# A change to a kernel

A Trainium2 kernel in raw Bass for eight cores. Each change is traced through the code before it is run; then its result is given, and at the end why.

## The inputs

From the reference program:

~~~python
kernel_name = 'mk_adaln_d1_jaxref_2048_075c8a'
~~~

The reference program's inputs, by name, type and shape, before any split over the cores:

~~~text
L0_attn_x: float32 [4, 2048, 2048]
L0_attn_wq: float32 [2048, 2048]
L0_attn_wk: float32 [2048, 2048]
L0_attn_wv: float32 [2048, 2048]
L0_attn_wo: float32 [2048, 2048]
L0_ffn_w1: float32 [8192, 2048]
L0_ffn_w2: float32 [8192, 2048]
L0_ffn_w3: float32 [2048, 8192]
L0_c: float32 [4, 2048]
L0_wmod: float32 [2048, 12288]
~~~

## The kernel

This version passes the check below. Parts that the changes do not touch are left out, as marked.

~~~python
import math
from contextlib import ExitStack
import numpy as np
import concourse.bass as bass
import concourse.mybir as mybir
from concourse.bass_utils import run_bass_kernel_spmd
F32 = mybir.dt.float32
BF16 = mybir.dt.bfloat16
AF = mybir.ActivationFunctionType
ALU = mybir.AluOpType
AX = mybir.AxisListType
B, T, D, NH, HD = 4, 2048, 2048, 16, 128
DFF = 8192
NKC = D // 128
NFC = DFF // 128
OWN = 1024
NTT = OWN // 128
SCALE_S = 1.0 / math.sqrt(HD)
MAGIC = 12582912.0
MODV = (2, 4, 3, 5)
TWO_PI = 2.0 * math.pi
CW1 = float(np.float32(TWO_PI))
# ... lines 23 to 25 left out
PI_HALF = float(np.float32(math.pi / 2))
PI_HALF_LO = float(np.float64(math.pi / 2) - np.float64(np.float32(math.pi / 2)))
PI_F = float(np.float32(math.pi))
NU = NH * NTT
def unit_items(u):
    h, i = u // 8, u % 8
    if h < 12:
        g = h // 4 + 1
        p = [("K", h + 1, t) for t in range(4)] + [("Q", h + 1, t) for t in range(2)]
        p += [("V", g, 4 * (h % 4) + t) for t in range(4)]
        place = {0: (0, 1), 1: ("a", 2), 2: (3, "m0"), 3: ("a", 4),
                 4: (5, 6), 5: ("a", 7), 6: (8, "m1"), 7: ("a", 9)}[i]
    elif h < 15:
        p = [("K", h + 1, t) for t in range(4)] + [("Q", h + 1, t) for t in range(2)]
        place = {0: (0, None), 1: ("a", 1), 2: (2, "m0"), 3: ("a", None),
                 4: (3, None), 5: ("a", 4), 6: (5, "m1"), 7: ("a", None)}[i]
    else:
        p = []
        place = {0: (None, None), 1: ("a", None), 2: ("m0", None), 3: ("a", None),
                 4: (None, None), 5: ("a", None), 6: ("m1", None), 7: ("a", None)}[i]
    out = []
    for w in place:
        if w is None or (w == "a" and u < 3):
            out.append(None)
        elif w == "a":
            out.append(("AV", (u - 3) // 2, 0))
        elif w == "m0" or w == "m1":
            out.append(("M", 2 * h + (w == "m1"), 0))
        else:
            out.append(p[w])
    return out
ITEMS = []
for tg in range(4):
    ITEMS += [("V", 0, 4 * tg + t) for t in range(4)]
    ITEMS.append(("K", 0, tg))
    if tg < 2:
        ITEMS.append(("Q", 0, tg))
for u in range(NU):
    ITEMS += [it for it in unit_items(u) if it]
ITEMS.append(("AV", 63, 0))
INDEX = {it: n for n, it in enumerate(ITEMS)}
FREED = []
for n, it in enumerate(ITEMS):
    FREED.append((FREED[n - 2] if n >= 2 else 0) + (2 if it[0] in "KQ" else 1))
DONE = {it: n + 1 for it, n in INDEX.items()}
ROPE_ORDER = [n for n, it in enumerate(ITEMS) if it[0] in "KQ"]
ROPED = {ITEMS[n]: m for m, n in enumerate(ROPE_ORDER)}
PIECES = [("k", 0), ("q", 0)]
# ... lines 74 to 77 left out
PIECE = {pc: n for n, pc in enumerate(PIECES)}
def piece_done(n):
    kind, i = PIECES[n]
    return DONE[{"k": ("K", i, 3), "q": ("Q", i, 1), "m": ("M", i // 2, 0)}[kind]]
def build(nc):
    x_d = nc.dram_tensor("x", [T, D], F32, kind="ExternalInput").ap()
    cvec_d = nc.dram_tensor("cvec", [128, NKC], F32, kind="ExternalInput").ap()
    pos_d = nc.dram_tensor("pos", [1, T], F32, kind="ExternalInput").ap()
    wmc_d = nc.dram_tensor("wmc", [8, 128, NKC, 512], F32, kind="ExternalInput").ap()
    wmr_d = nc.dram_tensor("wmr", [D, 4 * D], F32, kind="ExternalInput").ap()
    wq_d = nc.dram_tensor("wq", [NH, 128, NKC, 128], F32, kind="ExternalInput").ap()
    wk_d = nc.dram_tensor("wk", [NH, 128, NKC, 128], F32, kind="ExternalInput").ap()
    wv_d = nc.dram_tensor("wv", [4, 128, NKC, 512], F32, kind="ExternalInput").ap()
    wo_d = nc.dram_tensor("wo", [4, 128, NKC, 512], F32, kind="ExternalInput").ap()
    w1_d = nc.dram_tensor("w1", [NFC, 128, NKC * 128], F32, kind="ExternalInput").ap()
    w2_d = nc.dram_tensor("w2", [NFC, 128, NKC * 128], F32, kind="ExternalInput").ap()
    w3_d = nc.dram_tensor("w3", [4 * 16, 128, 4 * 512], F32, kind="ExternalInput").ap()
    out_d = nc.dram_tensor("out", [OWN, D], F32, kind="ExternalOutput").ap()
    y_d = nc.dram_tensor("yspill", [NH, 128, OWN], BF16, kind="Internal").ap()
    x2_d = nc.dram_tensor("x2spill", [OWN, D], F32, kind="Internal").ap()
    row_d = nc.dram_tensor("modrow", [4, D], F32, kind="Internal").ap()
# ... lines 99 to 103 left out
    def sb(name, shape, dtype, kb):
        return nc.alloc_sbuf_tensor_at(name, shape, dtype, offset=base + int(kb * 1024)).ap()
# ... lines 106 to 114 left out
    cst = sb("cst", [128, 4], F32, 4.09375)
    st = sb("st", [128, 24], F32, 4.125)
    mv = sb("mv", [128, 4], F32, 4.25)
# ... lines 118 to 122 left out
    tk = sb("tk", [128, 16], F32, 4.4375)
# ... lines 124 to 141 left out
    modt = sb("modt", [128, 512], F32, 204)
    mring = sb("mring", [128, 4 * NKC * 512], BF16, 5)
    xrg = sb("xrg", [128, 4 * 2048], F32, 149)
    xh03 = sb("xh03", [128, 4 * 2048], BF16, 97)
    xh45 = sb("xh45", [128, 2 * 2048], BF16, 181)
    ra = sb("ra", [64, 1024], F32, 81)
    rn = sb("rn", [64, 1024], F32, 85)
    rr = sb("rr", [64, 1024], F32, 89)
    rp = sb("rp", [64, 1024], F32, 93)
    ysb = sb("ysb", [128, NH * OWN], BF16, 5)
    wob = [sb("wo0", [128, NKC * 512], BF16, 113), sb("wo1", [128, NKC * 512], BF16, 81),
           sb("wo2", [128, NKC * 512], BF16, 37), sb("wo3", [128, NKC * 512], BF16, 53)]
# ... lines 154 to 177 left out
    PA = nc.alloc_psum_tensor("PA", [128, 2048], F32).ap()
    PB = nc.alloc_psum_tensor("PB", [128, 1024], F32).ap()
    PC = nc.alloc_psum_tensor("PC", [128, 1024], F32).ap()
    stack = ExitStack()
    def sem(name):
        return stack.enter_context(nc.semaphore(name))
    def sems(name, n):
        return [sem("%s%d" % (name, i)) for i in range(n)]
    ld_small, x_ld, mod_ld = sem("ld_small"), sems("x_ld", 4), sems("mod_ld", 4)
# ... lines 187 to 190 left out
    w_ld, x2_ld, out_st = sems("w_ld", 4), sems("x2_ld", 8), sems("out_st", 8)
    v_const, v_rope, v_hl, v_ca = sem("v_const"), sem("v_rope"), sem("v_hl"), sem("v_ca")
    v_bn, v_ag, v_rs, v_xh, v_ln = sem("v_bn"), sem("v_ag"), sem("v_rs"), sem("v_xh"), sem("v_ln")
    g_free = sems("g_free", 2)
    v_rot, v_max, v_bias, v_gate = sem("v_rot"), sem("v_max"), sem("v_bias"), sem("v_gate")
    v_rec, v_norm, v_tc, v_row = sem("v_rec"), sem("v_norm"), sem("v_tc"), sem("v_row")
    v_ws, v_ev, v_x2, v_bn2, v_ag2 = sem("v_ws"), sem("v_ev"), sem("v_x2"), sem("v_bn2"), sem("v_ag2")
# ... lines 198 to 201 left out
    a_rope, a_silu, a_std, a_ln, a_exp = (
        sem("a_rope"), sem("a_silu"), sem("a_std"), sem("a_ln"), sem("a_exp"))
# ... lines 204 to 208 left out
    pe_mod, pe_ln, pe_g, pe_s, pe_t = (
        sem("pe_mod"), sem("pe_ln"), sem("pe_g"), sem("pe_s"), sem("pe_t"))
# ... lines 211 to 213 left out
    def part(t, i, n):
        return t[:, i * n:(i + 1) * n]
    G = [part(PC, 0, 512), part(PC, 1, 512)]
    TB = [part(PB, 0, 512).bitcast(BF16), part(PB, 1, 512).bitcast(BF16)]
    LNB = [part(PA, i, 512).bitcast(BF16) for i in range(4)] + TB
    xh = [part(xh03, i, 2048) for i in range(4)] + [part(xh45, i, 2048) for i in range(2)]
# ... lines 220 to 223 left out
    ACC = [part(PA, i, 512) for i in range(4)] + [part(PB, i, 512) for i in range(2)] + G
# ... lines 225 to 228 left out
    LAST_PROJ = DONE[("Q", 15, 1)]
    mxt, amx, ainv, s3, dd, ms, rs3, m3 = [part(tok8, i, 8) for i in range(8)]
    def freed_for(items):
        need = [0, 0]
        for it in items:
            n = INDEX[it]
            need[n % 2] = max(need[n % 2], FREED[n])
        return need
    def chunk(n):
        return flat[n // 128][(n % 128) * 131072:(n % 128 + 1) * 131072].rearrange(
            "(p n) -> p n", p=128)
    def ring_of(tau, hf):
        return 3 * tau + hf if tau < 128 else 384 + 2 * (tau - 128) + hf
    def sync_program(e):
        e.dma_start(out=cvec[:, 0:NKC], in_=cvec_d[:, :]).then_inc(ld_small, 16)
        e.dma_start(out=tab[:, 0:3], in_=fr_d[:, :]).then_inc(ld_small, 16)
        e.dma_start(out=idf[:, :], in_=eye_d[:, :]).then_inc(ld_small, 16)
        e.dma_start(out=rp[:, :],
                    in_=pos_d[0:1, 0:1024].broadcast_to((64, 1024))).then_inc(ld_small, 16)
        for t in range(4):
            e.dma_start(out=part(xrg, t, 2048),
                        in_=x_d[t * 128:(t + 1) * 128, :]).then_inc(x_ld[t], 16)
        e.wait_ge(v_rope, 12)
        e.dma_start(out=rp[:, :],
                    in_=pos_d[0:1, 1024:2048].broadcast_to((64, 1024))).then_inc(ld_small, 16)
        for t in range(4, 16):
            e.wait_ge(v_xh, t - 3)
            e.dma_start(out=part(xrg, t % 4, 2048),
                        in_=x_d[t * 128:(t + 1) * 128, :]).then_inc(x_ld[t % 4], 16)
        def load_abs(n):
            e.dma_start(out=part(absr, n % 4, 1024), in_=chunk(n)).then_inc(abs_ld[n % 4], 16)
        e.wait_ge(v_xh, 16)
        e.wait_ge(pe_ln, 32)
        for n in range(4):
            load_abs(n)
        for u in range(NU):
# ... lines 265 to 280 left out
            if u == 122:
                e.wait_ge(v_norm, 121)
                e.wait_ge(row_st, 64 * 3)
                e.dma_start(out=gab[:, :],
                            in_=row_d[0:1, :].broadcast_to((128, D))).then_inc(ga_ld, 16)
                e.wait_ge(pe_g, LAST_PROJ)
                e.wait_ge(y_st[0], 16 * 30)
# ... lines 288 to 292 left out
        e.wait_ge(a_abs, 256)
        e.dma_start(out=cbb[:, :], in_=row_d[1:2, :].broadcast_to((128, D))).then_inc(cs_ld, 16)
        e.dma_start(out=sbb[:, :], in_=row_d[2:3, :].broadcast_to((128, D))).then_inc(cs_ld, 16)
        e.dma_start(out=part(xres, 1, 2048), in_=x_d[128:256, :]).then_inc(xr_ld[1], 16)
        for tt in range(NTT):
# ... lines 298 to 305 left out
        def slot_free(n):
            m = n - 4
            if m < 0:
                e.wait_ge(v_cb, 8)
                e.wait_ge(p_sb, 8)
            elif m < 384 and m % 3 == 2:
                e.wait_ge(a_abs, 256 + m // 3 + 1)
            elif m < 384:
                e.wait_ge(v_t, 2 * (m // 3) + m % 3 + 1)
            else:
                e.wait_ge(v_t, 256 + m - 384 + 1)
        def load_tile(tau):
            src = (w1_d, w2_d)[tau % 2][tau // 2] if tau < 128 else w3_d[tau - 128]
            for hf in range(2):
                n = ring_of(tau, hf)
                slot_free(n)
                e.dma_start(out=part(wld, n % 4, 1024),
                            in_=part(src, hf, 1024)).then_inc(w_ld[n % 4], 16)
            if tau < 128:
                n = 3 * tau + 2
                slot_free(n)
                e.dma_start(out=part(wld, n % 4, 1024),
                            in_=chunk(256 + tau)).then_inc(w_ld[n % 4], 16)
# ... lines 329 to 331 left out
        e.wait_ge(row_st, 64 * 4)
        e.dma_start(out=gbb[:, :], in_=row_d[3:4, :].broadcast_to((128, D))).then_inc(gb_ld, 16)
        def load_x2(m):
            dgq, tt = m // 8, m % 8
            e.dma_start(out=xo[tt][:, :],
                        in_=x2_d[tt * 128:(tt + 1) * 128, dgq * 512:(dgq + 1) * 512]).then_inc(
                x2_ld[tt], 16)
        def store_out(m):
            dgq, tt = m // 8, m % 8
            e.wait_ge(v_out, m + 1)
            e.dma_start(out=out_d[tt * 128:(tt + 1) * 128, dgq * 512:(dgq + 1) * 512],
                        in_=xo[tt][:, :]).then_inc(out_st[tt], 16)
# ... lines 344 to 359 left out
        for tt in range(8):
            e.wait_ge(out_st[tt], 16 * 4)
    def gpsimd_program(e):
        for m in range(8):
            if m >= 4:
                e.wait_ge(pe_mod, m - 3)
            e.dma_start(out=part(mring, m % 4, NKC * 512),
                        in_=wmc_d[m].rearrange("p k n -> p (k n)")).then_inc(mod_ld[m % 4], 16)
        def load_piece(n):
            kind, i = PIECES[n]
            if n >= 5:
                e.wait_ge(pe_g, piece_done(n - 5))
            if kind == "m":
                v, kc = MODV[i // 16] - 2, i % 16
                src = wmr_d[kc * 128:(kc + 1) * 128, v * D:(v + 1) * D]
            else:
                src = (wk_d if kind == "k" else wq_d)[i].rearrange("p k n -> p (k n)")
            e.dma_start(out=part(wrg, n % 5, 2048), in_=src).then_inc(wr_ld[n % 5], 16)
        def load_wv(g):
            if g:
                e.wait_ge(pe_g, DONE[("V", g - 1, 15)])
            e.dma_start(out=wvb[:, :], in_=wv_d[g].rearrange("p k n -> p (k n)")).then_inc(wv_ld, 16)
        def load_wo(c):
            e.dma_start(out=wob[c][:, :],
                        in_=wo_d[c].rearrange("p k n -> p (k n)")).then_inc(wo_ld[c], 16)
        load_wv(0)
        load_piece(0)
        load_piece(1)
        n = 2
        for h in range(NH):
            if h < 15:
                load_piece(n)
                load_piece(n + 1)
                n += 2
            if h % 4 == 0 and h < 12:
                load_wv(h // 4 + 1)
            if h == 13:
                e.wait_ge(pe_g, DONE[("AV", 47, 0)])
                load_wo(0)
                load_wo(1)
            for j in range(4):
                load_piece(n)
                n += 1
        e.wait_ge(pe_g, LAST_PROJ)
        load_wo(2)
        load_wo(3)
        e.wait_ge(cs_ld, 32)
        for tt in range(NTT):
            e.wait_ge(v_cb, tt + 1)
            e.tensor_tensor(out=h2b[tt % 2][:, :], in0=h2b[tt % 2][:, :], in1=sbb[:, :],
                            op=ALU.add).then_inc(p_sb)
        e.wait_ge(v_q, NTT)
        e.memset(sqacc[:, :], 0.0).then_inc(p_init)
        e.wait_ge(p_init, 1)
        for f in range(NFC):
            e.wait_ge(a_sqh, f + 1)
            if f:
                e.wait_ge(p_sq, f)
            e.tensor_tensor(out=sqacc[:, :], in0=sqacc[:, :], in1=ubuf[:, :],
                            op=ALU.add).then_inc(p_sq)
    def vector_program(e):
        e.memset(cst[:, 0:1], 1e-5)
# ... lines 422 to 430 left out
                        op=ALU.subtract).then_inc(v_hl)
        e.tensor_copy(out=smat.rearrange("p (k t) -> p k t", t=32),
                      in_=hl2[:, :, 0:1].broadcast_to((128, NKC, 32))).then_inc(v_hl)
        e.wait_ge(ld_small, 64)
        e.tensor_copy(out=idb[:, :], in_=idf[:, :]).then_inc(v_hl)
        e.wait_ge(a_rope, 6)
        for q in range(4):
            n, tb = 11 * q, q % 2
            if q == 2:
                e.wait_ge(ld_small, 80)
            if q:
                e.wait_ge(v_rope, n)
            e.tensor_scalar_mul(out=ra[:, :], in0=rp[:, :],
                                scalar1=tab[:, 6 + tb:7 + tb]).then_inc(v_rope)
            e.wait_ge(v_rope, n + 1)
            e.tensor_scalar(out=rn[:, :], in0=ra[:, :], scalar1=R2PI, scalar2=MAGIC,
                            op0=ALU.mult, op1=ALU.add).then_inc(v_rope)
            e.wait_ge(v_rope, n + 2)
            e.tensor_scalar_add(out=rn[:, :], in0=rn[:, :], scalar1=-MAGIC).then_inc(v_rope)
            if q:
                e.wait_ge(a_rope, 6 + q)
            e.wait_ge(v_rope, n + 3)
            e.scalar_tensor_tensor(out=rr[:, :], in0=rn[:, :], scalar=-CW1, in1=ra[:, :],
                                   op0=ALU.mult, op1=ALU.add).then_inc(v_rope)
            for i, cw in enumerate((CW2, CW3)):
                e.wait_ge(v_rope, n + 4 + i)
                e.scalar_tensor_tensor(out=rr[:, :], in0=rn[:, :], scalar=-cw, in1=rr[:, :],
                                       op0=ALU.mult, op1=ALU.add).then_inc(v_rope)
            e.wait_ge(v_rope, n + 6)
            if tb == 0:
                e.tensor_scalar_add(out=rr[:, :], in0=rr[:, :], scalar1=PI_HALF).then_inc(v_rope)
                e.wait_ge(v_rope, n + 7)
                e.tensor_scalar_add(out=rr[:, :], in0=rr[:, :], scalar1=PI_HALF_LO).then_inc(v_rope)
            else:
                e.tensor_scalar(out=ra[:, :], in0=rr[:, :], scalar1=-PI_F, scalar2=CW1,
                                op0=ALU.is_lt, op1=ALU.mult).then_inc(v_rope)
                e.wait_ge(v_rope, n + 7)
                e.tensor_tensor(out=rr[:, :], in0=rr[:, :], in1=ra[:, :], op=ALU.add).then_inc(v_rope)
            e.wait_ge(v_rope, n + 8)
            e.tensor_scalar(out=ra[:, :], in0=rr[:, :], scalar1=PI_F, scalar2=-CW1,
                            op0=ALU.is_gt, op1=ALU.mult).then_inc(v_rope)
            e.wait_ge(v_rope, n + 9)
            e.tensor_tensor(out=rr[:, :], in0=rr[:, :], in1=ra[:, :], op=ALU.add).then_inc(v_rope)
            e.wait_ge(v_rope, n + 10)
            e.tensor_scalar(out=rr[:, :], in0=rr[:, :], scalar1=-PI_F, scalar2=PI_F,
                            op0=ALU.max, op1=ALU.min).then_inc(v_rope)
        def ln_evict(m):
            tg, kp = m // 8, m % 8
            e.wait_ge(pe_ln, m + 1)
            for kc in (2 * kp, 2 * kp + 1):
                e.tensor_scalar(out=h_sb[:, kc * T + tg * 512:kc * T + (tg + 1) * 512],
                                in0=part(LNB[m % 6], kc % 2, 512), scalar1=modc[:, kc:kc + 1],
                                scalar2=modc[:, 16 + kc:17 + kc], op0=ALU.mult,
                                op1=ALU.add).then_inc(v_ln)
        def ln_stats(t):
            xt = part(xrg, t % 4, 2048)
            e.wait_ge(x_ld[t % 4], 16 * (t // 4 + 1))
            if t:
                e.wait_ge(v_ag, t)
            for c in range(4):
                i = e.bn_stats(out=st[:, c * 6:(c + 1) * 6], in_=part(xt, c, 512))
            i.then_inc(v_bn)
            e.wait_ge(v_bn, t + 1)
            e.bn_aggr(out=mv[:, 0:2], in_=st[:, :]).then_inc(v_ag)
            e.wait_ge(a_std, t + 1)
            if t:
                e.wait_ge(v_xh, t)
            e.reciprocal(out=mv[:, 3:4], in_=mv[:, 2:3]).then_inc(v_rs)
            e.wait_ge(v_rs, 2 * t + 1)
            e.tensor_scalar(out=tk[:, 0:1], in0=mv[:, 0:1], scalar1=mv[:, 3:4], scalar2=-1.0,
                            op0=ALU.mult, op1=ALU.mult).then_inc(v_rs)
            if t >= 6:
                e.wait_ge(pe_ln, 8 * ((t - 6) // 4 + 1))
            e.wait_ge(v_rs, 2 * t + 2)
            e.tensor_scalar(out=xh[t % 6], in0=xt, scalar1=mv[:, 3:4], scalar2=tk[:, 0:1],
                            op0=ALU.mult, op1=ALU.add).then_inc(v_xh)
        def rotate(kind, h, t):
            n = INDEX[(kind, h, t)]
            m = ROPED[(kind, h, t)]
            ps = G[n % 2]
            cs = slice(t * 512, (t + 1) * 512)
            dst = part(ksb, h % 2, T) if kind == "K" else part(qsb, h % 2, OWN)
            e.wait_ge(pe_g, n + 1)
            if m:
                b = ROPE_ORDER[m - 1]
                e.wait_ge(g_free[b % 2], FREED[b])
            e.tensor_tensor(out=rt1[:, :], in0=ps[0:64, :], in1=cosT[:, cs],
                            op=ALU.mult).then_inc(v_rot)
            e.tensor_tensor(out=rt2[0:32, :], in0=ps[32:64, :], in1=sinT[32:64, cs],
                            op=ALU.mult).then_inc(v_rot)
            e.tensor_tensor(out=rt2[32:64, :], in0=ps[0:32, :], in1=sinT[0:32, cs],
                            op=ALU.mult).then_inc(v_rot)
            e.wait_ge(v_rot, 3 * m + 3)
            e.tensor_tensor(out=dst[0:64, cs], in0=rt1[:, :], in1=rt2[:, :],
                            op=ALU.add).then_inc(g_free[n % 2])
        for t in range(4):
            ln_stats(t)
        e.wait_ge(pe_mod, 8)
        e.tensor_reduce(out=modc[:, :], in_=G[0][:, 0:64].rearrange("p (n t) -> p n t", t=2),
                        axis=AX.X, op=ALU.add).then_inc(v_ca)
        e.wait_ge(v_ca, 1)
        e.tensor_scalar_add(out=modc[:, 0:16], in0=modc[:, 0:16], scalar1=1.0).then_inc(v_ca)
        e.wait_ge(v_ca, 2)
        for kp in range(1, 8, 2):
            ln_evict(kp)
        for tg in range(4):
            if tg < 3:
                for t in range(4 * tg + 4, 4 * tg + 8):
                    ln_stats(t)
                for kp in range(1, 8, 2):
                    ln_evict(8 * tg + 8 + kp)
            rotate("K", 0, tg)
            if tg < 2:
                rotate("Q", 0, tg)
        def add_row(i):
            n, v = INDEX[("M", i, 0)], i // 8
            e.wait_ge(pe_g, n + 1)
            if i % 8 == 0:
                if v:
                    e.wait_ge(row_st, 64 * v)
                e.tensor_copy(out=modacc[:, :], in_=G[n % 2]).then_inc(g_free[n % 2])
                return
            before = INDEX[("M", i - 1, 0)]
            e.wait_ge(g_free[before % 2], FREED[before])
            e.tensor_tensor(out=modacc[:, :], in0=G[n % 2], in1=modacc[:, :],
                            op=ALU.add).then_inc(g_free[n % 2])
            if i % 8 == 7:
                e.wait_ge(g_free[n % 2], FREED[n])
                if v == 0 or v == 3:
                    ng = 4 if v else 0
                    e.tensor_scalar(out=modt[:, :], in0=modacc[:, :], scalar1=0.0, scalar2=2.0,
                                    op0=ALU.is_ge, op1=ALU.mult).then_inc(v_gate)
                    e.wait_ge(v_gate, ng + 1)
                    e.tensor_scalar_add(out=modt[:, :], in0=modt[:, :], scalar1=-1.0).then_inc(v_gate)
                    e.wait_ge(v_gate, ng + 2)
                    e.tensor_tensor(out=modacc[:, :], in0=modacc[:, :], in1=modt[:, :],
                                    op=ALU.mult).then_inc(v_gate)
                    e.wait_ge(v_gate, ng + 3)
                    e.tensor_scalar_max(out=modacc[:, :], in0=modacc[:, :],
                                        scalar1=0.25).then_inc(v_gate)
                    e.wait_ge(v_gate, ng + 4)
                    e.tensor_tensor(out=modacc[:, :], in0=modacc[:, :], in1=modt[:, :],
                                    op=ALU.mult).then_inc(v_row)
                else:
                    e.tensor_scalar_add(out=modacc[:, :], in0=modacc[:, :],
                                        scalar1=1.0 if v == 1 else 0.0).then_inc(v_row)
        def unit_evict(it):
            if it and it[0] in "KQ":
                rotate(*it)
            elif it and it[0] == "M":
                add_row(it[1])
        def copy_t(u):
            e.wait_ge(pe_t, 2 * u + 1)
            e.tensor_copy(out=ptr4[:, 0:8, u % 4 * 128:(u % 4 + 1) * 128],
                          in_=TB[0].rearrange("p (k s) -> p k s", k=8)).then_inc(v_tc)
# ... lines 586 to 653 left out
        def quantise(tt):
            e.wait_ge(a_qm, tt + 1)
            e.tensor_scalar_add(out=qtb[tt % 2][:, :], in0=h2b[tt % 2][:, :],
                                scalar1=-MAGIC).then_inc(v_q)
            e.wait_ge(v_tk, 6 * tt + 4)
            if tt:
                e.wait_ge(pe_du, tt)
            e.tensor_scalar_mul(out=dg1[:, :], in0=idf[:, :],
                                scalar1=d1c[:, tt:tt + 1]).then_inc(v_dg)
        def put_du(tt):
            e.wait_ge(pe_du, tt + 1)
            e.tensor_copy(out=part(du1, tt, 128), in_=G[1][:, 0:128]).then_inc(v_du)
# ... lines 666 to 751 left out
        e.reciprocal(out=ainv, in_=amx).then_inc(v_bd)
# ... lines 753 to 762 left out
        def quant3(k3):
            e.tensor_tensor(out=part(qt3, k3 % 2, 1024), in0=part(hff, k3, OWN), in1=sbc[:, :],
                            op=ALU.mult).then_inc(v_qt)
            e.wait_ge(v_qt, k3 + 1)
            e.tensor_scalar(out=part(hff, k3, OWN), in0=part(qt3, k3 % 2, 1024), scalar1=MAGIC,
                            scalar2=MAGIC, op0=ALU.add, op1=ALU.subtract).then_inc(v_q3)
        def out_scale():
            e.tensor_tensor(out=dd, in0=d2c[:, :], in1=d2c[:, :], op=ALU.mult).then_inc(v_bd)
            e.wait_ge(pe_bd, 3)
            e.wait_ge(v_bd, 8)
            e.scalar_tensor_tensor(out=ms, in0=PB[:, 0:8], scalar=1.0 / DFF, in1=dd, op0=ALU.mult,
                                   op1=ALU.mult).then_inc(v_bd)
        def out_scale2():
            e.wait_ge(a_bd, 1)
            e.reciprocal(out=rs3, in_=ms).then_inc(v_bd)
            e.wait_ge(v_bd, 10)
            e.tensor_tensor(out=m3, in0=mxt, in1=rs3, op=ALU.mult).then_inc(v_bd)
            e.wait_ge(v_bd, 11)
            e.tensor_scalar(out=m3, in0=m3, scalar1=1e-5, scalar2=1.0 / 127.0, op0=ALU.max,
                            op1=ALU.mult).then_inc(v_bd)
            e.wait_ge(v_bd, 12)
            e.tensor_scalar_mul(out=m3, in0=m3, scalar1=wsm[:, 2:3]).then_inc(v_bd)
            e.wait_ge(v_bd, 13)
            e.wait_ge(gb_ld, 16)
        def finish(m):
            dgq, tt = m // 8, m % 8
            e.wait_ge(pe_acc, m + 1)
            e.scalar_tensor_tensor(out=part(etmp, m % 2, 512), in0=ACC[tt], scalar=m3[:, tt:tt + 1],
                                   in1=part(gbb, dgq, 512), op0=ALU.mult,
                                   op1=ALU.mult).then_inc(v_acc)
            e.wait_ge(x2_ld[tt], 16 * (dgq + 1))
            e.wait_ge(v_acc, m + 1)
            e.tensor_tensor(out=xo[tt][:, :], in0=xo[tt][:, :], in1=part(etmp, m % 2, 512),
                            op=ALU.add).then_inc(v_out)
        for j in range(64):
            if j < 16:
# ... lines 799 to 809 left out
    def scalar_program(e):
        e.wait_ge(v_const, 1)
        e.activation(out=tab[:, 4:5], in_=tab[:, 3:4], func=AF.Ln).then_inc(a_rope)
        e.wait_ge(ld_small, 64)
        e.wait_ge(a_rope, 1)
        for j in range(2):
            e.activation(out=tab[:, 5 + 2 * j:6 + 2 * j], in_=tab[:, j:j + 1], func=AF.Identity,
                         scale=tab[:, 4:5]).then_inc(a_rope)
        e.wait_ge(a_rope, 3)
        e.activation(out=tab[:, 6:7], in_=tab[:, 5:6], func=AF.Exp, scale=-1.0 / 64.0).then_inc(a_rope)
        e.activation(out=tab[:, 7:8], in_=tab[:, 7:8], func=AF.Exp, scale=-1.0 / 64.0).then_inc(a_rope)
        e.wait_ge(a_rope, 5)
        e.activation(out=tab[:, 7:8], in_=tab[:, 7:8], func=AF.Identity,
                     scale=tab[:, 2:3]).then_inc(a_rope)
        e.activation(out=cvec[:, NKC:2 * NKC], in_=cvec[:, 0:NKC], func=AF.Silu).then_inc(a_silu)
        for q in range(4):
            e.wait_ge(v_rope, 11 * q + 11)
            e.activation(out=(cosT, sinT)[q % 2][:, (q // 2) * 1024:(q // 2 + 1) * 1024],
                         in_=rr[:, :], func=AF.Sin).then_inc(a_rope)
        def ln_std(t):
            e.wait_ge(v_ag, t + 1)
            e.activation(out=mv[:, 2:3], in_=mv[:, 1:2], func=AF.Sqrt,
                         bias=cst[:, 0:1]).then_inc(a_std)
        def ln_evict(m):
            tg, kp = m // 8, m % 8
            e.wait_ge(pe_ln, m + 1)
            for kc in (2 * kp, 2 * kp + 1):
                e.activation(out=h_sb[:, kc * T + tg * 512:kc * T + (tg + 1) * 512],
                             in_=part(LNB[m % 6], kc % 2, 512), func=AF.Identity,
                             scale=modc[:, kc:kc + 1], bias=modc[:, 16 + kc:17 + kc]).then_inc(a_ln)
        def evict(it):
            if it is None or it[0] == "M":
                return
            n = INDEX[it]
            ps = G[n % 2]
            e.wait_ge(pe_g, n + 1)
            if it[0] in "KQ":
                kind, h, t = it
                dst = part(ksb, h % 2, T) if kind == "K" else part(qsb, h % 2, OWN)
                e.activation(out=dst[64:128, t * 512:(t + 1) * 512], in_=ps[64:128, :],
                             func=AF.Identity).then_inc(g_free[n % 2])
            elif it[0] == "V":
                _, g, t = it
                e.activation(out=part(part(vsb, g % 2, NKC * 512), t, 512), in_=ps[:, :],
                             func=AF.Identity).then_inc(g_free[n % 2])
            else:
                p = it[1]
                if p < 60:
                    if p >= 2:
                        e.wait_ge(y_st[p % 2], 16 * (p // 2))
                    dst = part(yst, p % 2, 256)
                else:
                    dst = part(part(ysb, 15, OWN), p - 60, 256)
                e.activation(out=dst, in_=ps[:, 0:256], func=AF.Identity).then_inc(g_free[n % 2])
        for t in range(4):
            ln_std(t)
        e.wait_ge(v_ca, 2)
        for kp in range(0, 8, 2):
            ln_evict(kp)
        for tg in range(4):
            for t in range(4):
                evict(("V", 0, 4 * tg + t))
                if tg < 3:
                    ln_std(4 * tg + 4 + t)
            if tg < 3:
                for kp in range(0, 8, 2):
                    ln_evict(8 * tg + 8 + kp)
            evict(("K", 0, tg))
            if tg < 2:
                evict(("Q", 0, tg))
        def abs_sum(n, buf, ld, cnt):
            e.wait_ge(ld, cnt)
            e.activation(out=buf, in_=buf, func=AF.Abs, accum_out=accw[:, n:n + 1]).then_inc(a_abs)
        def copy_t(u):
            e.wait_ge(pe_t, 2 * u + 2)
            e.activation(out=ptr4[:, 8:16, u % 4 * 128:(u % 4 + 1) * 128],
                         in_=TB[1].rearrange("p (k s) -> p k s", k=8),
                         func=AF.Identity).then_inc(a_tc)
        for u in range(NU):
            if u:
# ... lines 890 to 903 left out
        def norm2(tt):
            e.wait_ge(v_rs2, 2 * tt + 2)
            if tt >= 2:
                e.wait_ge(v_q, tt - 1)
            e.activation(out=h2b[tt % 2][:, :], in_=part(xres, tt % 2, 2048), func=AF.Identity,
                         scale=mv[:, 3:4], bias=tk[:, 0:1]).then_inc(a_h2)
        def square2(tt):
            e.wait_ge(p_sb, tt + 1)
            if tt >= 2:
                e.wait_ge(pe_qt, 2 * tt - 2)
            e.activation(out=qtb[tt % 2][:, :], in_=h2b[tt % 2][:, :], func=AF.Square,
                         accum_out=tk[:, 7:8]).then_inc(a_sq2)
            e.wait_ge(a_sq2, tt + 1)
            e.activation(out=tk[:, 2:3], in_=tk[:, 7:8], func=AF.Sqrt, scale=1.0 / D,
                         bias=cst[:, 1:2]).then_inc(a_rt)
        def scale2(tt):
            e.wait_ge(v_tk, 6 * tt + 6)
            e.activation(out=h2b[tt % 2][:, :], in_=h2b[tt % 2][:, :], func=AF.Identity,
                         scale=tk[:, 6:7], bias=cst[:, 2:3]).then_inc(a_qm)
        def copy_q(tt):
            for hf in range(2):
                e.wait_ge(pe_qt, 2 * tt + hf + 1)
                e.activation(out=q123[:, 8 * hf:8 * hf + 8, tt * 128:(tt + 1) * 128],
                             in_=TB[hf].rearrange("p (k s) -> p k s", k=8),
                             func=AF.Identity).then_inc(a_q12)
        for tt in range(NTT + 1):
            if tt:
# ... lines 931 to 942 left out
        def round_w(tau):
# ... lines 944 to 948 left out
            for hf in range(2):
                n = ring_of(tau, hf)
                e.wait_ge(w_ld[n % 4], 16 * (n // 4 + 1))
                e.activation(out=part(wld, n % 4, 1024), in_=part(wld, n % 4, 1024),
                             func=AF.Identity, scale=rws[:, col:col + 1],
                             bias=cst[:, 2:3]).then_inc(a_mg)
            if tau < 128:
                n = 3 * tau + 2
                abs_sum(256 + tau, part(wld, n % 4, 1024), w_ld[n % 4], 16 * (n // 4 + 1))
        def square_h(f):
            e.wait_ge(v_h, f + 1)
            e.activation(out=ubuf[:, :], in_=part(hff, f, OWN), func=AF.Square).then_inc(a_sqh)
        round_w(0)
        round_w(1)
        for f in range(NFC):
# ... lines 964 to 966 left out
            e.wait_ge(v_u1, f + 1)
            e.activation(out=ubuf[:, :], in_=ubuf[:, :], func=AF.Silu).then_inc(a_su)
            round_w(2 * f + 3)
        square_h(NFC - 1)
        round_w(130)
        round_w(131)
        e.wait_ge(v_bd, 9)
        e.activation(out=ms, in_=ms, func=AF.Sqrt, bias=cst[:, 1:2]).then_inc(a_bd)
        for tau in range(132, 192):
            round_w(tau)
    def tensor_program(e):
        e.wait_ge(v_hl, 4)
        for m in range(8):
            e.wait_ge(mod_ld[m % 4], 16 * (m // 4 + 1))
            for nt in range(4):
                c = 4 * m + nt
# ... lines 983 to 985 left out
                                                               kc * 512 + (nt + 1) * 128],
                                 part(hl, kc, 2), start=(kc == 0), stop=(kc == NKC - 1))
            i.then_inc(pe_mod)
        def ln_transpose(tg):
            e.wait_ge(v_xh, 4 * tg + 4)
            for kp in range(8):
                m = 8 * tg + kp
                if m == 0:
                    e.wait_ge(v_ca, 2)
                if m >= 6:
                    e.wait_ge((a_ln, v_ln)[m % 2], 2 * ((m - 6) // 2 + 1))
                for kc in (2 * kp, 2 * kp + 1):
                    for tq in range(4):
                        i = e.matmul(part(LNB[m % 6], 4 * (kc % 2) + tq, 128),
                                     part(xh[(4 * tg + tq) % 6], kc, 128), idb[:, :],
                                     is_transpose=True)
                i.then_inc(pe_ln)
        def bank_wait(n):
            if n >= 2:
                e.wait_ge(g_free[n % 2], FREED[n - 2])
        def project(kind, h, t):
            n = INDEX[(kind, h, t)]
            bank_wait(n)
            if kind == "V":
                if t == 0:
                    e.wait_ge(wv_ld, 16 * (h + 1))
                for kc in range(NKC):
                    i = e.matmul(G[n % 2], h_sb[:, kc * T + t * 128:kc * T + (t + 1) * 128],
                                 part(wvb, kc, 512), start=(kc == 0), stop=(kc == NKC - 1))
            else:
                pc = PIECE[(kind.lower(), h)]
                if t == 0:
                    e.wait_ge(wr_ld[pc % 5], 16 * (pc // 5 + 1))
                for kc in range(NKC):
                    i = e.matmul(G[n % 2], part(part(wrg, pc % 5, 2048), kc, 128),
                                 h_sb[:, kc * T + t * 512:kc * T + (t + 1) * 512],
                                 start=(kc == 0), stop=(kc == NKC - 1))
            i.then_inc(pe_g)
# ... lines 1024 to 1038 left out
        def mod_rows(i):
            n = INDEX[("M", i, 0)]
            bank_wait(n)
            for r in range(2):
                pc = PIECE[("m", 2 * i + r)]
                kc = (2 * i + r) % 16
                e.wait_ge(wr_ld[pc % 5], 16 * (pc // 5 + 1))
                for j in range(4):
                    ins = e.matmul(G[n % 2][32 * j:32 * j + 32, :], part(smat, kc, 32),
                                   part(part(wrg, pc % 5, 2048), j, 512),
                                   start=(r == 0), stop=(r == 1))
            ins.then_inc(pe_g)
        def item(it):
            if it is None:
                return
            if it[0] == "AV":
                weigh_values(it[1])
            elif it[0] == "M":
                mod_rows(it[1])
            else:
                project(*it)
        def scores(u):
            h, i = u // 8, u % 8
            if i == 0:
                for b, cnt in enumerate(freed_for([("K", h, t) for t in range(4)]
                                                  + [("Q", h, t) for t in range(2)])):
                    e.wait_ge(g_free[b], cnt)
            if u:
                e.wait_ge(a_exp, u)
            for kb in range(4):
                ins = e.matmul(part(PA, kb, 512), part(part(qsb, h % 2, OWN), i, 128),
                               part(part(ksb, h % 2, T), kb, 512), start=True, stop=True)
            ins.then_inc(pe_s)
        def transpose_p(u):
            e.wait_ge(v_norm, u + 1)
            for hf in range(2):
                if u:
                    e.wait_ge((v_tc, a_tc)[hf], u)
                for j in range(8):
                    i = e.matmul(part(TB[hf], j, 128), part(part(pex, u % 2, 2048), 8 * hf + j, 128),
                                 idb[:, :], is_transpose=True)
                i.then_inc(pe_t)
        ln_transpose(0)
        for tg in range(4):
            e.wait_ge(a_ln, 8 * tg + 8)
            e.wait_ge(v_ln, 8 * tg + 8)
            for t in range(4):
                project("V", 0, 4 * tg + t)
            if tg < 3:
                ln_transpose(tg + 1)
            project("K", 0, tg)
            if tg < 2:
                project("Q", 0, tg)
        for u in range(NU):
            scores(u)
            item(unit_items(u)[0])
            if u:
# ... lines 1096 to 1194 left out
def _host_prep(inputs, b, half):
    x = np.asarray(inputs["L0_attn_x"][b])
    own = half * OWN
    pos = (np.arange(T) + own) % T
    c = np.asarray(inputs["L0_c"][b])
    return {"x": np.ascontiguousarray(x[pos]).astype(np.float32),
            "cvec": np.ascontiguousarray(c.reshape(NKC, 128).T).astype(np.float32),
            "pos": pos.astype(np.float32).reshape(1, T)}
def _til(w, no, ni):
    return np.ascontiguousarray(
        np.asarray(w).reshape(no // 128, 128, ni // 128, 128).transpose(0, 3, 2, 1)
    ).astype(np.float32)
def _wide(w):
    return np.ascontiguousarray(
        np.asarray(w).T.reshape(NKC, 128, 4, 512).transpose(2, 1, 0, 3)).astype(np.float32)
# ... lines 1210 to 1233 left out
        b, half = core // 2, core % 2
# ... lines 1235 to 1240 left out
        b, half = core // 2, core % 2
# ... lines 1242 to 1245 left out
~~~

## The check

Each version is built for the chip and then run in the instruction-level simulator with its race detector on. The run must end, and the outputs must be finite and agree with the reference within bounds. A version can fail by a data race, a semaphore race, a deadlock, NaN or inf, wrong values, a read of memory that it has not written, or a refusal by the build. The simulator fills memory that was never written with NaN and refuses most reads of bytes that still belong to an earlier tile.

## Change 1, to the kernel above

~~~diff
--- before.py
+++ after.py
@@ -56,10 +56,10 @@
     return out
 ITEMS = []
 for tg in range(4):
-    ITEMS += [("V", 0, 4 * tg + t) for t in range(4)]
     ITEMS.append(("K", 0, tg))
     if tg < 2:
         ITEMS.append(("Q", 0, tg))
+    ITEMS += [("V", 0, 4 * tg + t) for t in range(4)]
 for u in range(NU):
     ITEMS += [it for it in unit_items(u) if it]
 ITEMS.append(("AV", 63, 0))
@@ -142,12 +142,15 @@
     modt = sb("modt", [128, 512], F32, 204)
     mring = sb("mring", [128, 4 * NKC * 512], BF16, 5)
     xrg = sb("xrg", [128, 4 * 2048], F32, 149)
+    st4 = sb("st4", [128, 4 * 24], F32, 201)
+    mv4 = sb("mv4", [128, 8], F32, 201.375)
+    ln4 = sb("ln4", [128, 12], F32, 201.5)
     xh03 = sb("xh03", [128, 4 * 2048], BF16, 97)
     xh45 = sb("xh45", [128, 2 * 2048], BF16, 181)
     ra = sb("ra", [64, 1024], F32, 81)
     rn = sb("rn", [64, 1024], F32, 85)
     rr = sb("rr", [64, 1024], F32, 89)
-    rp = sb("rp", [64, 1024], F32, 93)
+    rp = [sb("rp0", [64, 1024], F32, 93), sb("rp1", [64, 1024], F32, 69)]
     ysb = sb("ysb", [128, NH * OWN], BF16, 5)
     wob = [sb("wo0", [128, NKC * 512], BF16, 113), sb("wo1", [128, NKC * 512], BF16, 81),
            sb("wo2", [128, NKC * 512], BF16, 37), sb("wo3", [128, NKC * 512], BF16, 53)]
@@ -191,6 +194,7 @@
     w_ld, x2_ld, out_st = sems("w_ld", 4), sems("x2_ld", 8), sems("out_st", 8)
     v_const, v_rope, v_hl, v_ca = sem("v_const"), sem("v_rope"), sem("v_hl"), sem("v_ca")
     v_bn, v_ag, v_rs, v_xh, v_ln = sem("v_bn"), sem("v_ag"), sem("v_rs"), sem("v_xh"), sem("v_ln")
+    a_xh = sem("a_xh")
     g_free = sems("g_free", 2)
     v_rot, v_max, v_bias, v_gate = sem("v_rot"), sem("v_max"), sem("v_bias"), sem("v_gate")
     v_rec, v_norm, v_tc, v_row = sem("v_rec"), sem("v_norm"), sem("v_tc"), sem("v_row")
@@ -243,21 +247,22 @@
         e.dma_start(out=cvec[:, 0:NKC], in_=cvec_d[:, :]).then_inc(ld_small, 16)
         e.dma_start(out=tab[:, 0:3], in_=fr_d[:, :]).then_inc(ld_small, 16)
         e.dma_start(out=idf[:, :], in_=eye_d[:, :]).then_inc(ld_small, 16)
-        e.dma_start(out=rp[:, :],
-                    in_=pos_d[0:1, 0:1024].broadcast_to((64, 1024))).then_inc(ld_small, 16)
+        for half in range(2):
+            e.dma_start(out=rp[half][:, :], in_=pos_d[0:1, half * 1024:(half + 1) * 1024].broadcast_to(
+                (64, 1024))).then_inc(ld_small, 16)
         for t in range(4):
             e.dma_start(out=part(xrg, t, 2048),
                         in_=x_d[t * 128:(t + 1) * 128, :]).then_inc(x_ld[t], 16)
-        e.wait_ge(v_rope, 12)
-        e.dma_start(out=rp[:, :],
-                    in_=pos_d[0:1, 1024:2048].broadcast_to((64, 1024))).then_inc(ld_small, 16)
         for t in range(4, 16):
-            e.wait_ge(v_xh, t - 3)
+            if t == 6:
+                e.wait_ge(mod_ld[3], 32)
+            e.wait_ge((v_xh, a_xh)[t % 2], (t - 4) // 2 + 1)
             e.dma_start(out=part(xrg, t % 4, 2048),
                         in_=x_d[t * 128:(t + 1) * 128, :]).then_inc(x_ld[t % 4], 16)
         def load_abs(n):
             e.dma_start(out=part(absr, n % 4, 1024), in_=chunk(n)).then_inc(abs_ld[n % 4], 16)
-        e.wait_ge(v_xh, 16)
+        e.wait_ge(v_xh, 8)
+        e.wait_ge(a_xh, 8)
         e.wait_ge(pe_ln, 32)
         for n in range(4):
             load_abs(n)
@@ -360,7 +365,7 @@
         for tt in range(8):
             e.wait_ge(out_st[tt], 16 * 4)
     def gpsimd_program(e):
-        for m in range(8):
+        def load_mod(m):
             if m >= 4:
                 e.wait_ge(pe_mod, m - 3)
             e.dma_start(out=part(mring, m % 4, NKC * 512),
@@ -382,9 +387,12 @@
         def load_wo(c):
             e.dma_start(out=wob[c][:, :],
                         in_=wo_d[c].rearrange("p k n -> p (k n)")).then_inc(wo_ld[c], 16)
-        load_wv(0)
+        for m in range(7):
+            load_mod(m)
         load_piece(0)
         load_piece(1)
+        load_mod(7)
+        load_wv(0)
         n = 2
         for h in range(NH):
             if h < 15:
@@ -431,16 +439,14 @@
                         op=ALU.subtract).then_inc(v_hl)
         e.tensor_copy(out=smat.rearrange("p (k t) -> p k t", t=32),
                       in_=hl2[:, :, 0:1].broadcast_to((128, NKC, 32))).then_inc(v_hl)
-        e.wait_ge(ld_small, 64)
+        e.wait_ge(ld_small, 80)
         e.tensor_copy(out=idb[:, :], in_=idf[:, :]).then_inc(v_hl)
         e.wait_ge(a_rope, 6)
         for q in range(4):
             n, tb = 11 * q, q % 2
-            if q == 2:
-                e.wait_ge(ld_small, 80)
             if q:
                 e.wait_ge(v_rope, n)
-            e.tensor_scalar_mul(out=ra[:, :], in0=rp[:, :],
+            e.tensor_scalar_mul(out=ra[:, :], in0=rp[q // 2][:, :],
                                 scalar1=tab[:, 6 + tb:7 + tb]).then_inc(v_rope)
             e.wait_ge(v_rope, n + 1)
             e.tensor_scalar(out=rn[:, :], in0=ra[:, :], scalar1=R2PI, scalar2=MAGIC,
@@ -483,27 +489,45 @@
                                 scalar2=modc[:, 16 + kc:17 + kc], op0=ALU.mult,
                                 op1=ALU.add).then_inc(v_ln)
         def ln_stats(t):
-            xt = part(xrg, t % 4, 2048)
-            e.wait_ge(x_ld[t % 4], 16 * (t // 4 + 1))
-            if t:
+            q = t % 4
+            if q == 0 and t:
                 e.wait_ge(v_ag, t)
+            e.wait_ge(x_ld[q], 16 * (t // 4 + 1))
             for c in range(4):
-                i = e.bn_stats(out=st[:, c * 6:(c + 1) * 6], in_=part(xt, c, 512))
+                i = e.bn_stats(out=st4[:, q * 24 + c * 6:q * 24 + (c + 1) * 6],
+                               in_=xrg[:, q * 2048 + c * 512:q * 2048 + (c + 1) * 512])
             i.then_inc(v_bn)
-            e.wait_ge(v_bn, t + 1)
-            e.bn_aggr(out=mv[:, 0:2], in_=st[:, :]).then_inc(v_ag)
-            e.wait_ge(a_std, t + 1)
-            if t:
-                e.wait_ge(v_xh, t)
-            e.reciprocal(out=mv[:, 3:4], in_=mv[:, 2:3]).then_inc(v_rs)
-            e.wait_ge(v_rs, 2 * t + 1)
-            e.tensor_scalar(out=tk[:, 0:1], in0=mv[:, 0:1], scalar1=mv[:, 3:4], scalar2=-1.0,
-                            op0=ALU.mult, op1=ALU.mult).then_inc(v_rs)
+        def ln_means(tg):
+            if tg:
+                e.wait_ge(v_rs, 2 * tg)
+                e.wait_ge(a_std, tg)
+            e.wait_ge(v_bn, 4 * tg + 4)
+            for q in range(4):
+                e.bn_aggr(out=mv4[:, 2 * q:2 * q + 2], in_=part(st4, q, 24)).then_inc(v_ag)
+        def ln_scales(tg):
+            e.wait_ge(a_std, tg + 1)
+            if tg:
+                e.wait_ge(v_xh, 2 * tg)
+                e.wait_ge(a_xh, 2 * tg)
+            e.reciprocal(out=ln4[:, 4:8], in_=ln4[:, 0:4]).then_inc(v_rs)
+            e.wait_ge(v_rs, 2 * tg + 1)
+            e.scalar_tensor_tensor(out=ln4[:, 8:12], in0=mv4.rearrange("p (q t) -> p q t", t=2)[:, :, 0],
+                                   scalar=-1.0, in1=ln4[:, 4:8], op0=ALU.mult,
+                                   op1=ALU.mult).then_inc(v_rs)
+            e.wait_ge(v_rs, 2 * tg + 2)
+        def ln_apply(t):
+            q = t % 4
             if t >= 6:
                 e.wait_ge(pe_ln, 8 * ((t - 6) // 4 + 1))
-            e.wait_ge(v_rs, 2 * t + 2)
-            e.tensor_scalar(out=xh[t % 6], in0=xt, scalar1=mv[:, 3:4], scalar2=tk[:, 0:1],
-                            op0=ALU.mult, op1=ALU.add).then_inc(v_xh)
+            e.tensor_scalar(out=xh[t % 6], in0=part(xrg, q, 2048), scalar1=ln4[:, 4 + q:5 + q],
+                            scalar2=ln4[:, 8 + q:9 + q], op0=ALU.mult, op1=ALU.add).then_inc(v_xh)
+        def ln_group(tg):
+            for q in range(4):
+                ln_stats(4 * tg + q)
+            ln_means(tg)
+            ln_scales(tg)
+            ln_apply(4 * tg)
+            ln_apply(4 * tg + 2)
         def rotate(kind, h, t):
             n = INDEX[(kind, h, t)]
             m = ROPED[(kind, h, t)]
@@ -523,8 +547,7 @@
             e.wait_ge(v_rot, 3 * m + 3)
             e.tensor_tensor(out=dst[0:64, cs], in0=rt1[:, :], in1=rt2[:, :],
                             op=ALU.add).then_inc(g_free[n % 2])
-        for t in range(4):
-            ln_stats(t)
+        ln_group(0)
         e.wait_ge(pe_mod, 8)
         e.tensor_reduce(out=modc[:, :], in_=G[0][:, 0:64].rearrange("p (n t) -> p n t", t=2),
                         axis=AX.X, op=ALU.add).then_inc(v_ca)
@@ -535,13 +558,13 @@
             ln_evict(kp)
         for tg in range(4):
             if tg < 3:
-                for t in range(4 * tg + 4, 4 * tg + 8):
-                    ln_stats(t)
-                for kp in range(1, 8, 2):
-                    ln_evict(8 * tg + 8 + kp)
+                ln_group(tg + 1)
             rotate("K", 0, tg)
             if tg < 2:
                 rotate("Q", 0, tg)
+            if tg < 3:
+                for kp in range(1, 8, 2):
+                    ln_evict(8 * tg + 8 + kp)
         def add_row(i):
             n, v = INDEX[("M", i, 0)], i // 8
             e.wait_ge(pe_g, n + 1)
@@ -810,7 +833,7 @@
     def scalar_program(e):
         e.wait_ge(v_const, 1)
         e.activation(out=tab[:, 4:5], in_=tab[:, 3:4], func=AF.Ln).then_inc(a_rope)
-        e.wait_ge(ld_small, 64)
+        e.wait_ge(ld_small, 80)
         e.wait_ge(a_rope, 1)
         for j in range(2):
             e.activation(out=tab[:, 5 + 2 * j:6 + 2 * j], in_=tab[:, j:j + 1], func=AF.Identity,
@@ -826,10 +849,19 @@
             e.wait_ge(v_rope, 11 * q + 11)
             e.activation(out=(cosT, sinT)[q % 2][:, (q // 2) * 1024:(q // 2 + 1) * 1024],
                          in_=rr[:, :], func=AF.Sin).then_inc(a_rope)
-        def ln_std(t):
-            e.wait_ge(v_ag, t + 1)
-            e.activation(out=mv[:, 2:3], in_=mv[:, 1:2], func=AF.Sqrt,
-                         bias=cst[:, 0:1]).then_inc(a_std)
+        def ln_std(tg):
+            e.wait_ge(v_ag, 4 * tg + 4)
+            if tg:
+                e.wait_ge(v_rs, 2 * tg)
+            e.activation(out=ln4[:, 0:4], in_=mv4.rearrange("p (q t) -> p q t", t=2)[:, :, 1],
+                         func=AF.Sqrt, bias=cst[:, 0:1]).then_inc(a_std)
+        def ln_apply(t):
+            q = t % 4
+            e.wait_ge(v_rs, 2 * (t // 4) + 2)
+            if t >= 6:
+                e.wait_ge(pe_ln, 8 * ((t - 6) // 4 + 1))
+            e.activation(out=xh[t % 6], in_=part(xrg, q, 2048), func=AF.Identity,
+                         scale=ln4[:, 4 + q:5 + q], bias=ln4[:, 8 + q:9 + q]).then_inc(a_xh)
         def ln_evict(m):
             tg, kp = m // 8, m % 8
             e.wait_ge(pe_ln, m + 1)
@@ -861,22 +893,25 @@
                 else:
                     dst = part(part(ysb, 15, OWN), p - 60, 256)
                 e.activation(out=dst, in_=ps[:, 0:256], func=AF.Identity).then_inc(g_free[n % 2])
-        for t in range(4):
-            ln_std(t)
+        ln_std(0)
+        ln_apply(1)
+        ln_apply(3)
         e.wait_ge(v_ca, 2)
         for kp in range(0, 8, 2):
             ln_evict(kp)
         for tg in range(4):
-            for t in range(4):
-                evict(("V", 0, 4 * tg + t))
-                if tg < 3:
-                    ln_std(4 * tg + 4 + t)
-            if tg < 3:
-                for kp in range(0, 8, 2):
-                    ln_evict(8 * tg + 8 + kp)
             evict(("K", 0, tg))
             if tg < 2:
                 evict(("Q", 0, tg))
+            if tg < 3:
+                ln_std(tg + 1)
+                ln_apply(4 * tg + 5)
+                ln_apply(4 * tg + 7)
+            for t in range(4):
+                evict(("V", 0, 4 * tg + t))
+                if tg < 3 and t:
+                    for kp in ((0,), (2,), (4, 6))[t - 1]:
+                        ln_evict(8 * tg + 8 + kp)
         def abs_sum(n, buf, ld, cnt):
             e.wait_ge(ld, cnt)
             e.activation(out=buf, in_=buf, func=AF.Abs, accum_out=accw[:, n:n + 1]).then_inc(a_abs)
@@ -986,9 +1021,10 @@
                                                                kc * 512 + (nt + 1) * 128],
                                  part(hl, kc, 2), start=(kc == 0), stop=(kc == NKC - 1))
             i.then_inc(pe_mod)
-        def ln_transpose(tg):
-            e.wait_ge(v_xh, 4 * tg + 4)
-            for kp in range(8):
+        def ln_transpose(tg, kps):
+            e.wait_ge(v_xh, 2 * tg + 2)
+            e.wait_ge(a_xh, 2 * tg + 2)
+            for kp in kps:
                 m = 8 * tg + kp
                 if m == 0:
                     e.wait_ge(v_ca, 2)
@@ -1078,17 +1114,17 @@
                     i = e.matmul(part(TB[hf], j, 128), part(part(pex, u % 2, 2048), 8 * hf + j, 128),
                                  idb[:, :], is_transpose=True)
                 i.then_inc(pe_t)
-        ln_transpose(0)
+        ln_transpose(0, range(8))
         for tg in range(4):
             e.wait_ge(a_ln, 8 * tg + 8)
             e.wait_ge(v_ln, 8 * tg + 8)
-            for t in range(4):
-                project("V", 0, 4 * tg + t)
-            if tg < 3:
-                ln_transpose(tg + 1)
             project("K", 0, tg)
             if tg < 2:
                 project("Q", 0, tg)
+            for t in range(4):
+                project("V", 0, 4 * tg + t)
+                if tg < 3 and t:
+                    ln_transpose(tg + 1, ((0, 1), (2, 3), (4, 5, 6, 7))[t - 1])
         for u in range(NU):
             scores(u)
             item(unit_items(u)[0])
~~~

### Trace

1. Hunks in order.
- `ITEMS`: K, Q now precede V in each of four groups.
- SBUF: `st4` (201), `mv4` (201.375), `ln4` (201.5), and `rp` split into 93 and 69.
- New semaphore `a_xh`.
- Sync: both `pos` halves are loaded at once; x loads wait alternately on `v_xh` and `a_xh`, with `mod_ld[3]` >= 32 at t=6; the final waits become 8 and 8.
- GpSimd: order is mod 0..6, pieces 0 and 1, mod 7, wv 0.
- Vector: `ld_small` 80 and `rp[q // 2]`; LN is done in groups of four; even tiles are applied here; evictions follow rotates.
- Scalar: `ld_small` 80; `ln_std` per group; odd tiles are applied here; evictions are interleaved with V.
- Tensor: `ln_transpose(tg, kps)` is cut into pieces between V projections.

2. Space. `mring` is 4·16·512·2 = 65536 B, so it covers 5..69 KB. `rp1` covers 69..73. `st4` is 384 B and ends exactly at 201.375; `mv4` is 32 B and ends at 201.40625; `ln4` is 48 B from 201.5. They do not overlap each other or `modt` at 204. `xh45` ends at 189. Who else owns 69..73 and 201..201.55 stands in left-out lines and stays open.

3. Could `rp1` be overwritten early if attention buffers such as `ksb` sit there? The first K eviction on Scalar follows its Sin loop, whose last wait is `v_rope` 44, after all reads of `rp[1]`. Vector's rotate is later still, after `v_rope` 34 waits. Even that alias is ordered.

4. `ld_small`. Five DMAs give 80, and the printed waits on both engines are 80, the full total. No partial count is used. The old wait for `v_rope` 12 protected the single `rp`; with two buffers nothing needs it.

5. Does the mod prefetch hang? Loads 4, 5, 6 wait `pe_mod` 1, 2, 3; load 7 waits 4. Tensor needs only `v_hl` 4 and `mod_ld`. Pieces 0 and 1 have no wait. Sync's `mod_ld[3]` >= 32 needs loads 3 and 7; load 7 is issued after `pe_mod` 4, which consumed load 3, so the two never share the count in flight. No cycle with x tiles: `pe_mod` does not depend on them.

6. xrg reuse. t=4 waits `v_xh` 1 (tile 0), t=5 `a_xh` 1 (tile 1), t=6 `v_xh` 2 (tile 2), t=7 `a_xh` 2 (tile 3), t=15 `a_xh` 6 (tile 11). Every apply follows `v_rs`, hence `v_bn`, so statistics reads are over as well.

7. Statistics. `ln_stats(4)` waits `v_ag` 4, so the four `bn_aggr` have read `st4`; slots within a group are disjoint. `ln_means(1)` waits `v_rs` 2 and `a_std` 1, the two readers of `mv4`, and `v_bn` 8. `ln_std(1)` waits `v_ag` 8 and `v_rs` 2, so the old reciprocal has read `ln4[:, 0:4]`. `ln_scales(1)` waits `a_std` 2, `v_xh` 2, `a_xh` 2: all four applies have read `ln4[:, 4:12]`. Its second operation waits `v_rs` 3; the means come from `bn_aggr`, ordered through `a_std`. The closing `v_rs` 4 wait covers the pointer scalars; the Trainium skill's VectorE page warns that these read stale without a semaphore. For tg=3 the values are 6, 3, 16 and 8, consistent.

8. Arithmetic and operands. Column 0 of each pair is the mean, column 1 the variance, as with the old `mv`. `(mean * -1.0) * rstd` is the old shift. Shapes are [128,4] with step 2 and step 1, fp32, both starting at partition 0. Identity with pointer scale and bias computes scale·x + bias. Legal.

9. `xh` ring. Tiles 4 and 5 use fresh slots. t=6 and 7 wait `pe_ln` 8 (tiles 0, 1). t=8, 9 also wait 8 (tiles 2, 3). t=10, 11 wait 16 (tiles 4, 5). t=12, 13 wait 16 (tiles 6, 7). t=14, 15 wait 24 (tiles 8, 9). Each is right. Transposes wait `v_xh` and `a_xh` at 2tg+2, every tile of the group.

10. Item order. Group 0: K0 Q1 V2..5; group 1: K6 Q7 V8..11; group 2: K12 V13..16; group 3: K17 V18..21; units start at 22 as before. Tensor and Scalar issue K, then Q, then V; Vector rotates K, then Q. `FREED[0]`=2, `FREED[1]`=2, `FREED[2]`=3, `FREED[3]`=3. Rotate Q0 waits `g_free[0]` 2; rotate K n=6 waits `g_free[1]` 2, its previous rope item. Bank waits chain each n after n-2, so no later increment substitutes.

11. Is there a cycle in tg=0? Tensor does n=0, 1 and then n=2 waits `g_free[0]` 2. Scalar evicts K, Q, then `ln_std(1)` waits `v_ag` 8. Vector's `ln_group(1)` gives that from the x tiles alone, then takes `a_std` 2, applies 4 and 6 (`pe_ln` 8 already reached) and rotates. n=2 proceeds. After V1, m=8 needs `a_ln` 4 and m=9 `v_ln` 4, both long past at 8. Scalar evicts V1, then m=8 at `pe_ln` 9, produced before V2. n=4 needs `g_free[0]` 3, V0's eviction. m=10, 11 need 6; m=12, 13 need 8; m=14 needs `a_ln` 10 (m=8 evicted after V1); m=15 needs `v_ln` 10 (m=9 on Vector, after rotates). Scalar evicts 12 and 14 after V3. Closed.

12. Middle trip, tg=1. Tensor waits 16 and 16, delivered by those evictions. Vector's `ln_apply(10)` and Scalar's `ln_apply(11)` want `pe_ln` 16, already issued in tg=0. m=16 needs `a_ln` 12, which is m=10. In tg=2, t=14 needs `pe_ln` 24, finished with Vector having evicted group 2 first. In tg=3 no LN work remains and all waits are 32.

13. PSUM. Transposes use PA and PB, projections PC. LN evictions by Scalar take banks 0, 2, 4 and by Vector 1, 3, 5; a K bank is shared on partitions 0-63 against 64-127, separate quadrants. G[0]'s modulation result is read before `v_ca` 2, which m=0 waits for, before K0 writes.

14. Later phases. Could Vector overwrite xrg while Scalar applies tile 15? Its evictions of group 3 wait `pe_ln` above 24, and those transposes waited `a_xh` 8. Sync waits both counts and `pe_ln` 32. `load_wv(1)` waits DONE V15 = 22, reachable with wv 0 and pieces 0, 1. `weigh_values` is partly left out, but any unit item with n>=23 passes bank waits that imply V15 was evicted.

15. Weighing. No printed line yields a race, cycle or wrong value. The riskiest new access is Scalar's read of `ln4` beside Vector's rewrite, closed by `e.wait_ge(a_xh, 2 * tg)`. The remaining risk is an unseen owner of the bytes at 201 KB or 69 KB. The forecast is a pass.

Verdict before the run: it passes the check (chance of passing: 85 in 100).

### Result

The version passed the check. It also gave the right result on a Trainium2 chip.

## Why change 1 passed

A near version deadlocked:

~~~text
DeadlockException: Deadlock detected!
simulate(): machine quiescent with 5 timeline(s) still parked — deadlock:
  Core 0: ACT waits for PE, PE waits for ACT.
  Core 0: ACT is stuck at I-7684 (EventSemaphore, just before kernel.py:869): pe_ln (Sem217) is 8 and must be >= 9. PE I-11503 (Matmult, kernel.py:1034) would add 1, but comes 27 instructions after I-11476, where PE is stuck; 23 more instructions would add to it.
  Core 0: PE is stuck at I-11476 (EventSemaphore, just before kernel.py:1048): g_free1 (Sem165) is 2 and must be >= 3. ACT I-7688 (Activation, kernel.py:885) would add 1, but comes 4 instructions after I-7684, where ACT is stuck; 176 more instructions would add to it.
[cut]
~~~

From that version to this one:

~~~diff
--- before.py
+++ after.py
@@ -910,6 +910,7 @@
             for t in range(4):
                 evict(("V", 0, 4 * tg + t))
-                if tg < 3:
-                    ln_evict(8 * tg + 8 + 2 * t)
+                if tg < 3 and t:
+                    for kp in ((0,), (2,), (4, 6))[t - 1]:
+                        ln_evict(8 * tg + 8 + kp)
         def abs_sum(n, buf, ld, cnt):
             e.wait_ge(ld, cnt)
@@ -1021,8 +1022,8 @@
                                  part(hl, kc, 2), start=(kc == 0), stop=(kc == NKC - 1))
             i.then_inc(pe_mod)
-        def ln_transpose(tg):
+        def ln_transpose(tg, kps):
             e.wait_ge(v_xh, 2 * tg + 2)
             e.wait_ge(a_xh, 2 * tg + 2)
-            for kp in range(8):
+            for kp in kps:
                 m = 8 * tg + kp
                 if m == 0:
@@ -1114,5 +1115,5 @@
                                  idb[:, :], is_transpose=True)
                 i.then_inc(pe_t)
-        ln_transpose(0)
+        ln_transpose(0, range(8))
         for tg in range(4):
             e.wait_ge(a_ln, 8 * tg + 8)
@@ -1123,6 +1124,6 @@
             for t in range(4):
                 project("V", 0, 4 * tg + t)
-            if tg < 3:
-                ln_transpose(tg + 1)
+                if tg < 3 and t:
+                    ln_transpose(tg + 1, ((0, 1), (2, 3), (4, 5, 6, 7))[t - 1])
         for u in range(NU):
             scores(u)
~~~

The easiest place to break is the interleaving of V evictions with LN evictions on Scalar, since PC has two banks and each projection waits for the one two items back. In group 0 the V items are n=2 to 5, and `bank_wait` makes V3 (n=5) wait for `FREED[3]`, which is `g_free[1]` at 3, added by Scalar's eviction of V1.

The near version's Scalar ran `ln_evict(8)` straight after V0. That waits for `pe_ln` 9, but the first group-1 transpose came only after all four V projections. V3 needed V1's eviction, queued behind that wait. The message names both halves: `pe_ln` is 8 and must be >= 9, and `g_free1` is 2 and must be >= 3. The PE distance of 27 fits: V3's 16 matmuls, two `xh` waits, one `a_ln` wait, then eight transposes, the last of which increments.

Here `if tg < 3 and t:` makes Scalar evict V1 before m=8, and the tensor loop issues m=8 and 9 after V1, before V2. V3 follows m=10 and 11, by which time nothing that Scalar awaits before or at V1 lies behind V3. Later pairs match: m=10 after V2, m=12 and 14 after V3. The rule comes from the code and the message: on in-order queues, two engines must not each wait for an increment that is queued behind the other's wait.

The trace in hindsight. The forecast was right. Step 11 decided it: it walked the tg=0 order and placed "Scalar evicts V1, then m=8 at `pe_ln` 9, produced before V2". It gave the bank wait for n=4 but left out n=5, `g_free[1]` at 3, which is the wait the near version hung on; the order it printed does close that wait. The pass settles step 2's doubt about owners of the bytes at 69 KB and 201 KB, as far as this check can see, and the chip run gave the right result too. Steps 2 and 14 leaned on left-out lines, for those owners and for `weigh_values`.

To carry over. When transposes and evictions are interleaved with projections that share two PSUM banks, walk both in-order queues through every bank wait of the first group, the last item's included. Check that each eviction which frees a bank stands ahead of any wait for work that is issued after that bank's next user.
